# A change to a kernel

A Trainium2 kernel in raw Bass for eight cores. Each change is traced through the code before it is run; then its result is given, and at the end why.

## The inputs

From the reference program:

~~~python
kernel_name = 'mk_rec_standalone_d1_rec_r8_054f4d'
~~~

The reference program's inputs, by name, type and shape, before any split over the cores:

~~~text
r_sequence_ids: int32 [1024, 200]
r_retrieved_indices: int32 [1024, 50]
L0_rec_item_embeddings: float32 [12500, 512]
L0_rec_W_rec: float32 [512, 512]
L0_rec_b_rec: float32 [512]
L0_rec_gate_W: float32 [512, 1024]
L0_rec_gate_b: float32 [512]
L0_rec_proj_W: float32 [12500, 512]
L0_rec_proj_b: float32 [12500]
~~~

## The kernel

This version passes the check below.

~~~python
from contextlib import ExitStack
import concourse.bass as bass
from concourse import mybir
ACT = mybir.ActivationFunctionType
ALU = mybir.AluOpType
F32 = mybir.dt.float32
F32R = mybir.dt.float32r
BF16 = mybir.dt.bfloat16
I32 = mybir.dt.int32
U16 = mybir.dt.uint16
U8 = mybir.dt.uint8
FP8 = mybir.dt.float8e5
P = 128
CORES = 8
BATCH, SEQ, TOPK, ITEMS, HID = 1024, 200, 50, 12500, 512
ROWS = BATCH // CORES
KT = HID // P
HI = -(-(ITEMS + 1) // P)
TILE_HIST, TILE_RETR = SEQ // 2, TOPK // 2
TILE_IDS = TILE_HIST + TILE_RETR
LO_WORDS, HI_WORDS = P // 2, HI // 2
RETR_WEIGHT = 256
FP8_ONE, FP8_RETR_WEIGHT = 0x3C, 0x5C
NO_ITEM = 63 << 8
SIDE, DUP = 4, 4
GROUP_ROWS = 4 * [24] + [16, 8, 8]
GROUP_FIRST = [sum(GROUP_ROWS[:g]) for g in range(len(GROUP_ROWS))]
GROUPS, G = len(GROUP_ROWS), max(GROUP_ROWS)
ONEHOTS = 4
ACT_GROUPS = (0, 1, 2, 3, 5)
TABLE_ROWS = 8
TABLE_SPANS = [(g, r, min(r + TABLE_ROWS, GROUP_FIRST[g] + GROUP_ROWS[g]))
               for g in range(GROUPS) for r in range(GROUP_FIRST[g], GROUP_FIRST[g] + GROUP_ROWS[g], TABLE_ROWS)]
TABLES = len(TABLE_SPANS)
TABLE_SLOTS = 3
FIRST_TILES = 12
LATE_TABLES = range(TABLES - TABLE_SLOTS, TABLES)
WARM_UP, BETWEEN, KEEP_BUSY = 31, {0: 4, 1: 4, 2: 4}, 3
NCOL = 512
NBLK = -(-ITEMS // NCOL)
LAST_COLS = ITEMS - (NBLK - 1) * NCOL
BIAS_P, BIAS_N = NBLK, NCOL
QUARTERS = 4
QUARTER = P // QUARTERS
BIAS_COLS = NBLK // QUARTERS * NCOL + LAST_COLS
E_UNITS = HI // 2
W_UNITS = NBLK * KT // 2
UNITS = E_UNITS + W_UNITS
RAW, EXTRA, PARTS = 16, 8, 4
TAIL = 3
COUNT_AT = 2
BIAS_STORE, BIAS_LOAD = 20, 36
GATE_AFTER = RAW - 1
EARLY_SPLITS, SPLIT_AT = 1, 0
STAGE = 3
STORES = [sum(i % STAGE == s for i in list(range(NBLK // 2)) + [NBLK // 2 - 1, NBLK // 2]) for s in range(STAGE)]
assert NBLK % QUARTERS == 1 and ROWS == P and TILE_IDS <= P and HI % 2 == 0 and TAIL < PARTS
assert SEQ < RETR_WEIGHT and TOPK < RETR_WEIGHT
assert 4 * EXTRA * 2 * HID + 2 * (BIAS_COLS + 3 * BIAS_N) <= 2 * G * ONEHOTS * 2 * (LO_WORDS + HI_WORDS)
EARLY = (2 * 2 * G * ONEHOTS * (LO_WORDS + HI_WORDS) + 2 * (LO_WORDS + SIDE * HI_WORDS + P + DUP * 2 * ROWS)
         + (2 * 4 + 5 * 2) * 2 * ROWS + 2 * HI * ROWS)
SPARE = EARLY - 4 * (EXTRA * 2 * HID + STAGE * 2 * NCOL + 2 * HID + 5 * KT * ROWS) - 2 * (BIAS_COLS + 3 * BIAS_N)
def group_tables(g):
    return [i for i in range(TABLES) if TABLE_SPANS[i][0] == g]
def act_fixes(g):
    return sum(h <= g for h in ACT_GROUPS)
def block_cols(n):
    return NCOL if n < NBLK - 1 else LAST_COLS
def raw_slot(u):
    if u < E_UNITS:
        return u % RAW
    w = (u - E_UNITS) % (RAW + EXTRA)
    return RAW + w if w < EXTRA else (E_UNITS + w - EXTRA) % RAW
def raw_before(u):
    return next((v for v in range(u - 1, -1, -1) if raw_slot(v) == raw_slot(u)), None)
def raw_loads(u):
    return sum(raw_slot(v) == raw_slot(u) for v in range(u + 1))
def load_order():
    units = list(range(UNITS))
    return units[:GATE_AFTER + 1] + ["gate"] + units[GATE_AFTER + 1:]
def build(nc, ids, emb, w_rec, b_rec, w_gate, b_gate, w_proj, b_proj, out):
    bias_dram = nc.dram_tensor("bias_dram", (3, BIAS_P * BIAS_N), BF16, kind="Internal").ap()
    with ExitStack() as ctx:
        def sb(name, shape, dt, stack=ctx):
            return stack.enter_context(nc.sbuf_tensor(name, shape, dt))
        def sem(name):
            return ctx.enter_context(nc.semaphore(name))
        raw = sb("raw", [P, RAW, 2 * HID], F32)
        high = sb("high", [P, PARTS, 2 * HID], F32R)
        low = sb("low", [P, PARTS, 2 * HID], F32R)
        weight = sb("weight", [P, PARTS, 2, 2, ROWS], F32R)
        ident = sb("ident", [P, P], F32)
        ones = sb("ones", [P, P], BF16)
        brec_sb = sb("brec_sb", [P, KT], F32)
        bgate_sb = sb("bgate_sb", [P, KT], F32)
        bias_sb = sb("bias_sb", [P, BIAS_N], F32)
        row_i = sb("row_i", [P, 1], I32)
        is_hist = sb("is_hist", [P, 1], F32)
        is_retr = sb("is_retr", [P, 1], F32)
        wrap = sb("wrap", [P, 1], F32)
        bad_hist = sb("bad_hist", [P, 1], F32)
        word_factor = sb("word_factor", [P, 1], F32)
        word_shift = sb("word_shift", [P, 1], F32)
        length = sb("length", [P, 1], F32)
        recip = sb("recip", [P, 1], F32)
        sigmoid_out = sb("sigmoid_out", [P, 1], F32)
        with ExitStack() as early:
            lo_word = sb("lo_word", [P, ONEHOTS, 2 * G, LO_WORDS], U16, early)
            hi_word = sb("hi_word", [P, ONEHOTS, 2 * G // SIDE, HI_WORDS, SIDE], U16, early)
            lo_ramp = sb("lo_ramp", [P, LO_WORDS], U16, early)
            hi_ramp = sb("hi_ramp", [P, HI_WORDS, SIDE], U16, early)
            column = sb("column", [P, P], U16, early)
            lo_runs = sb("lo_runs", [P, 2 * ROWS, DUP], U16, early)
            raw_ids = sb("raw_ids", [P, 2 * ROWS], I32, early)
            from_end = sb("from_end", [P, 2 * ROWS], F32, early)
            no_item = sb("no_item", [P, 2 * ROWS], BF16, early)
            mask = sb("mask", [P, 2, ROWS], BF16, early)
            item = sb("item", [P, 2 * ROWS], U16, early)
            lo_id = sb("lo_id", [P, 2 * ROWS], U16, early)
            hi_id = sb("hi_id", [P, 2 * ROWS], U16, early)
            counts = sb("counts", [P, HI, ROWS], U16, early)
        with ExitStack() as later:
            raw_extra = sb("raw_extra", [P, EXTRA, 2 * HID], F32, later)
            bias_row = sb("bias_row", [P, BIAS_COLS], BF16, later)
            bias_part = sb("bias_part", [P, 3, BIAS_N], BF16, later)
            stage = sb("stage", [P, STAGE, 2 * NCOL], F32, later)
            pooled = sb("pooled", [P, HID], F32, later)
            retr = sb("retr", [P, HID], F32, later)
            pooled_t = sb("pooled_t", [P, KT, ROWS], F32, later)
            retr_t = sb("retr_t", [P, KT, ROWS], F32, later)
            user = sb("user", [P, KT, ROWS], F32, later)
            gate = sb("gate", [P, KT, ROWS], F32, later)
            mix = sb("mix", [P, KT, ROWS], F32, later)
            sb("spare", [P, SPARE // 4], F32, later)
            wgate_sb = sb("wgate_sb", [P, 2 * KT, HID], F32, later)
            wrec_sb = sb("wrec_sb", [P, KT, HID], F32, later)
        mix_high, mix_low = (weight[:, slot, :, :, :].rearrange("p t w b -> p (t w) b") for slot in (0, 1))
        psum = ctx.enter_context(nc.psum_tensor("psum", [P, 8, 512], F32))
        hist_sum, retr_sum = psum[:, 0, :], psum[:, 1, :]
        table = psum[:, 2:8, :].rearrange("p (s c) (d n) -> p s (c d) n", s=TABLE_SLOTS, d=TABLE_ROWS // 2)
        valid_count = psum[:, 2, 0:1]
        pooled_turn = psum[:, 2:4, 0:2 * P].rearrange("p h (k b) -> p h k b", k=2)
        retr_turn = psum[:, 4, :].rearrange("p (k b) -> p k b", k=KT)
        user_sum = [psum[:, bank, 0:ROWS] for bank in (5, 6, 7, 0)]
        gate_sum = [psum[:, bank, 0:ROWS] for bank in (1, 2, 3, 4)]
        logits = [psum[:, bank, 0:NCOL] for bank in (5, 6, 7, 0, 1, 2, 3, 4)]
        def raw_of(u):
            s = raw_slot(u)
            return raw[:, s, :] if s < RAW else raw_extra[:, s - RAW, :]
        def width(u):
            return 2 * HID if u < E_UNITS else 2 * block_cols((u - E_UNITS) // 2)
        def cols_of(g):
            return slice(2 * GROUP_FIRST[g], 2 * (GROUP_FIRST[g] + GROUP_ROWS[g]))
        def sets_of(g):
            return 2 * GROUP_ROWS[g] // SIDE
        lo_bytes = lo_word.rearrange("p s c w -> p (s c w)").bitcast(FP8)\
            .rearrange("p (s c v) -> p s c v", s=ONEHOTS, v=P)
        hi_bytes = hi_word.rearrange("p s h j r -> p (s h j r)").bitcast(FP8)\
            .rearrange("p (s h j r c) -> p s h j r c", s=ONEHOTS, h=2 * G // SIDE, r=SIDE, c=2)
        count_bytes = counts.bitcast(U8).rearrange("p h (b c) -> p h c b", c=2)
        ids_loaded = sem("ids_loaded")
        small_loaded = sem("small_loaded")
        raw_loaded = [sem(f"raw_loaded{s}") for s in range(RAW + EXTRA)]
        weights_loaded = sem("weights_loaded")
        bias_stored = sem("bias_stored")
        bias_loaded = sem("bias_loaded")
        stored = [sem(f"stored{s}") for s in range(STAGE)]
        ramps_ready = sem("ramps_ready")
        dve_step = sem("dve_step")
        mask_ready = sem("mask_ready")
        lo_split = sem("lo_split")
        lo_spread = sem("lo_spread")
        hi_compared = sem("hi_compared")
        lo_compared = sem("lo_compared")
        late_hi_ready = sem("late_hi_ready")
        hi_ready = sem("hi_ready")
        lo_ready = sem("lo_ready")
        table_ready = sem("table_ready")
        table_taken = sem("table_taken")
        rest_taken = sem("rest_taken")
        count_ready = sem("count_ready")
        length_ready = sem("length_ready")
        bias_ready = sem("bias_ready")
        high_ready = sem("high_ready")
        low_ready = sem("low_ready")
        hist_weight_ready = sem("hist_weight_ready")
        retr_weight_ready = sem("retr_weight_ready")
        early_weight_ready = sem("early_weight_ready")
        unit_used = sem("unit_used")
        hist_done = sem("hist_done")
        pooled_ready = sem("pooled_ready")
        pooled_turned = sem("pooled_turned")
        pooled_t_ready = sem("pooled_t_ready")
        retr_ready = sem("retr_ready")
        retr_turned = sem("retr_turned")
        retr_t_ready = sem("retr_t_ready")
        user_done = sem("user_done")
        user_ready = sem("user_ready")
        gate_done = sem("gate_done")
        gate_ready = sem("gate_ready")
        mix_whole = sem("mix_whole")
        mix_high_ready = sem("mix_high_ready")
        mix_low_ready = sem("mix_low_ready")
        block_taken = sem("block_taken")
        block = ctx.enter_context(nc.Block())
        @block.sync
        def _(sp):
            def load_unit(u):
                before = raw_before(u)
                if before is not None:
                    sp.wait_ge(low_ready, before + 1)
                elif raw_slot(u) >= RAW:
                    sp.wait_ge(unit_used, 1)
                src = emb[u] if u < E_UNITS else w_proj[u - E_UNITS]
                sp.dma_start(raw_of(u)[:, 0:width(u)], src[:, 0:width(u)]).then_inc(raw_loaded[raw_slot(u)], 16)
            sp.dma_start(raw_ids[:, :], ids).then_inc(ids_loaded, 16)
            sp.wait_ge(ids_loaded, 16)
            for step in load_order():
                if step == "gate":
                    sp.dma_start(wgate_sb[:, :, :], w_gate).then_inc(weights_loaded, 16)
                    sp.dma_start(wrec_sb[:, :, :], w_rec).then_inc(weights_loaded, 16)
                else:
                    load_unit(step)
                    if step == RAW - 1:
                        sp.dma_start(brec_sb[:, :], b_rec).then_inc(small_loaded, 16)
                        sp.dma_start(bgate_sb[:, :], b_gate).then_inc(small_loaded, 16)
                        sp.dma_start(bias_sb[0:BIAS_P, :], b_proj).then_inc(small_loaded, 16)
        @block.gpsimd
        def _(pool):
            nc.gpsimd.iota(row_i[:, :], pattern=[[0, 1]], base=0, channel_multiplier=1).then_inc(ramps_ready, 1)
            nc.gpsimd.memset(ones[:, :], 1.0).then_inc(ramps_ready, 1)
            nc.gpsimd.iota(hi_ramp[:, :, :], pattern=[[2 * P, HI_WORDS], [0, SIDE]], base=P,
                           channel_multiplier=0).then_inc(ramps_ready, 1)
            nc.gpsimd.iota(lo_ramp[:, :], pattern=[[2, LO_WORDS]], base=1, channel_multiplier=0)\
                .then_inc(ramps_ready, 1)
            nc.gpsimd.iota(column[:, :], pattern=[[1, P]], base=0, channel_multiplier=0).then_inc(ramps_ready, 1)
        @block.scalar
        def _(act):
            def spread_lo(cols):
                nc.scalar.activation(lo_runs[:, cols, :],
                                     lo_id[:, cols].unsqueeze(2).broadcast_to([P, cols.stop - cols.start, DUP]),
                                     ACT.Copy).then_inc(lo_spread, 1)
            def take_table(i):
                _, first, stop = TABLE_SPANS[i]
                tiles = FIRST_TILES if i in LATE_TABLES else HI
                act.wait_ge(table_ready, i + 1)
                nc.scalar.activation(
                    counts[:, 0:tiles, first:stop],
                    table[:, i % TABLE_SLOTS, 0:stop - first, 0:tiles].rearrange("p b h -> p h b"),
                    ACT.Copy).then_inc(table_taken, 1)
            def take_rest(i):
                _, first, stop = TABLE_SPANS[i]
                nc.scalar.activation(
                    counts[:, FIRST_TILES:HI, first:stop],
                    table[:, i % TABLE_SLOTS, 0:stop - first, FIRST_TILES:HI].rearrange("p b h -> p h b"),
                    ACT.Copy).then_inc(rest_taken, 1)
            def hi_onehots(g):
                act.wait_ge(hi_compared, g + 1)
                words = hi_word[:, g % ONEHOTS, 0:sets_of(g)]
                nc.scalar.activation(words, words, ACT.Relu, scale=word_factor[:, :], bias=word_shift[:, :])\
                    .then_inc(hi_ready, 1)
            def retr_weight(u):
                nc.scalar.activation(weight[:, u % PARTS, :, 1, :], count_bytes[:, 2 * u:2 * u + 2, 1, :],
                                     ACT.Copy).then_inc(retr_weight_ready, 1)
            def split_high(u):
                act.wait_ge(raw_loaded[raw_slot(u)], 16 * raw_loads(u))
                if u >= PARTS:
                    act.wait_ge(unit_used, u - PARTS + 1)
                nc.scalar.activation(high[:, u % PARTS, 0:width(u)], raw_of(u)[:, 0:width(u)],
                                     ACT.Copy).then_inc(high_ready, 1)
            def store_bias():
                act.wait_ge(bias_ready, 1)
                act.dma_start(bias_dram.rearrange("j (p n) -> p j n", p=BIAS_P),
                              bias_part[0:BIAS_P, :, :]).then_inc(bias_stored, 16)
            def load_bias():
                act.wait_ge(bias_stored, 16)
                whole = bias_dram[:, 0:(NBLK - 1) * NCOL].rearrange("j (n c) -> j n c", c=NCOL)
                for r in range(QUARTERS):
                    act.dma_start(bias_row[QUARTER * r:QUARTER * r + 3, 0:NBLK // QUARTERS * NCOL],
                                  whole[:, r::QUARTERS, :]).then_inc(bias_loaded, 16)
                act.dma_start(bias_row[0:3, NBLK // QUARTERS * NCOL:], bias_dram[:, (NBLK - 1) * NCOL:ITEMS])\
                    .then_inc(bias_loaded, 16)
            def mix_top(o):
                act.wait_ge(mix_whole, o + 1)
                nc.scalar.activation(mix_high[:, o, :], mix[:, o, :], ACT.Copy).then_inc(mix_high_ready, 1)
            def take_logits(n):
                s, half = n // 2 % STAGE, n % 2
                act.wait_ge(unit_used, E_UNITS + (n + 1) * KT // 2)
                if n // 2 >= STAGE and half == 0:
                    act.wait_ge(stored[s], 16 * (n // 2 // STAGE))
                nc.scalar.activation(stage[:, s, half * NCOL:half * NCOL + block_cols(n)], logits[n % 8][:, 0:block_cols(n)],
                                     ACT.Copy).then_inc(block_taken, 1)
            def store(first, blocks):
                s = first // 2 % STAGE
                act.wait_ge(block_taken, first + blocks)
                half, cols = first % 2, sum(block_cols(n) for n in range(first, first + blocks))
                act.dma_start(out[:, first * NCOL:first * NCOL + cols],
                              stage[:, s, half * NCOL:half * NCOL + cols]).then_inc(stored[s], 16)
            act.wait_ge(ramps_ready, 2)
            nc.scalar.activation(sigmoid_out[:, :], ones[:, 0:1], ACT.Sigmoid)
            act.wait_ge(lo_split, 1)
            spread_lo(cols_of(0))
            spread_lo(slice(cols_of(0).stop, 2 * ROWS))
            for g in range(GROUPS):
                if g in ACT_GROUPS:
                    hi_onehots(g)
                if g > 0:
                    for i in group_tables(g - 1):
                        take_table(i)
                if g == SPLIT_AT:
                    for u in range(EARLY_SPLITS):
                        split_high(u)
            for i in group_tables(GROUPS - 1):
                take_table(i)
            act.wait_ge(table_taken, TABLES)
            for u in range(E_UNITS):
                if u == FIRST_TILES // 2:
                    act.wait_ge(rest_taken, TABLE_SLOTS)
                if u >= EARLY_SPLITS:
                    split_high(u)
                    retr_weight(u)
                if 1 <= u <= TABLE_SLOTS:
                    take_rest(LATE_TABLES[u - 1])
                if u == BIAS_STORE:
                    store_bias()
                if u == BIAS_LOAD:
                    load_bias()
            split_high(E_UNITS)
            for half in range(2):
                act.wait_ge(pooled_turned, half + 1)
                nc.scalar.activation(pooled_t[:, 2 * half:2 * half + 2, :], pooled_turn[:, half, :, :],
                                     ACT.Copy).then_inc(pooled_t_ready, 1)
            act.wait_ge(unit_used, E_UNITS)
            nc.scalar.activation(retr[:, :], retr_sum, ACT.Copy, scale=1.0 / TOPK).then_inc(retr_ready, 1)
            act.wait_ge(small_loaded, 48)
            for o in range(KT):
                act.wait_ge(user_done, o + 1)
                nc.scalar.activation(user[:, o, :], user_sum[o], ACT.Identity,
                                     bias=brec_sb[:, o:o + 1]).then_inc(user_ready, 1)
                if o == 1:
                    act.wait_ge(retr_turned, 1)
                    nc.scalar.activation(retr_t[:, :, :], retr_turn, ACT.Copy).then_inc(retr_t_ready, 1)
            for u in range(1, PARTS):
                split_high(E_UNITS + u)
            for o in range(KT):
                act.wait_ge(gate_done, o + 1)
                nc.scalar.activation(gate[:, o, :], gate_sum[o], ACT.Sigmoid,
                                     bias=bgate_sb[:, o:o + 1]).then_inc(gate_ready, 1)
                if o > 0:
                    mix_top(o - 1)
            mix_top(KT - 1)
            for n in range(NBLK):
                for w in (2 * n + PARTS, 2 * n + PARTS + 1):
                    if w < W_UNITS:
                        split_high(E_UNITS + w)
                    if w == 2 * n + PARTS and n >= 2 and n % 2 == 0 and n < NBLK - 1:
                        store(n - 2, 2)
                take_logits(n)
                if n >= NBLK - 3:
                    store(n, 1)
            for s in range(STAGE):
                act.wait_ge(stored[s], 16 * STORES[s])
        @block.vector
        def _(dve):
            steps = [0]
            def then(ins):
                steps[0] += 1
                ins.then_inc(dve_step, 1)
                dve.wait_ge(dve_step, steps[0])
            def find_items():
                dve.wait_ge(ids_loaded, 16)
                nc.vector.tensor_scalar(from_end[:, :], raw_ids[:, :], 0.0, wrap[:, :], ALU.is_lt, ALU.mult)\
                    .then_inc(dve_step, 1)
                nc.vector.tensor_scalar(no_item[:, :], raw_ids[:, :], 0.0, bad_hist[:, :], ALU.is_equal, ALU.mult)
                steps[0] += 1
                dve.wait_ge(dve_step, steps[0])
                then(nc.vector.scalar_tensor_tensor(raw_ids[:, :], raw_ids[:, :], is_retr[:, :], from_end[:, :],
                                                    ALU.add, ALU.add))
                then(nc.vector.scalar_tensor_tensor(item[:, :], raw_ids[:, :], float(ITEMS), no_item[:, :],
                                                    ALU.min, ALU.max))
            def split_items():
                nc.vector.tensor_scalar(lo_id[:, :], item[:, :], P - 1, None, ALU.bitwise_and).then_inc(lo_split, 1)
                then(nc.vector.tensor_scalar(hi_id[:, :], item[:, :], -P & 0x3FFF, None, ALU.bitwise_and))
            def count_ids():
                nc.vector.tensor_scalar(mask[:, :, :].rearrange("p t (s r) -> p s t r", r=SIDE),
                                        raw_ids[:, :].rearrange("p (s t r) -> p s t r", t=2, r=SIDE),
                                        0.0, None, ALU.not_equal).then_inc(mask_ready, 1)
            def compare_hi(g):
                if g >= ONEHOTS:
                    dve.wait_ge(table_ready, group_tables(g - ONEHOTS)[-1] + 1)
                shape = [P, sets_of(g), HI_WORDS, SIDE]
                ids = hi_id[:, cols_of(g)].rearrange("p (s r) -> p s r", r=SIDE)
                nc.vector.tensor_tensor(hi_word[:, g % ONEHOTS, 0:sets_of(g)],
                                        hi_ramp[:, :, :].unsqueeze(1).broadcast_to(shape),
                                        ids.unsqueeze(2).broadcast_to(shape), ALU.bitwise_xor)\
                    .then_inc(hi_compared, 1)
            def compare_lo(g):
                dve.wait_ge(lo_spread, 1 if g == 0 else 2)
                cols = cols_of(g)
                shape = [P, cols.stop - cols.start, LO_WORDS // DUP, DUP]
                nc.vector.tensor_tensor(
                    lo_word[:, g % ONEHOTS, 0:cols.stop - cols.start, :].rearrange("p c (a b) -> p c a b", b=DUP),
                    lo_ramp[:, :].rearrange("p (a b) -> p a b", b=DUP).unsqueeze(1).broadcast_to(shape),
                    lo_runs[:, cols, :].unsqueeze(2).broadcast_to(shape), ALU.bitwise_xor).then_inc(lo_compared, 1)
            def hi_onehots(g):
                dve.wait_ge(hi_compared, g + 1)
                words = hi_word[:, g % ONEHOTS, 0:sets_of(g)]
                nc.vector.tensor_scalar(words, words, word_factor[:, :], word_shift[:, :], ALU.mult, ALU.add)\
                    .then_inc(late_hi_ready, 1)
            def lo_onehots(g):
                dve.wait_ge(lo_compared, g + 1)
                words = lo_word[:, g % ONEHOTS, 0:2 * GROUP_ROWS[g], :]
                nc.vector.tensor_scalar(words, words, float(-255 * FP8_ONE), float(FP8_ONE << 8), ALU.mult, ALU.add)\
                    .then_inc(lo_ready, 1)
            def hist_weight(u):
                if u >= PARTS:
                    dve.wait_ge(high_ready, u + 1)
                nc.vector.tensor_copy(weight[:, u % PARTS, :, 0, :], count_bytes[:, 2 * u:2 * u + 2, 0, :])\
                    .then_inc(hist_weight_ready, 1)
            def split_low(u):
                dve.wait_ge(high_ready, u + 1)
                nc.vector.tensor_tensor(low[:, u % PARTS, 0:width(u)], raw_of(u)[:, 0:width(u)],
                                        high[:, u % PARTS, 0:width(u)].bitcast(F32), ALU.subtract)\
                    .then_inc(low_ready, 1)
            def split_bias():
                dve.wait_ge(small_loaded, 48)
                whole, parts = bias_sb[0:BIAS_P, :], bias_part[0:BIAS_P, :, :]
                then(nc.vector.tensor_copy(parts[:, 0, :], whole))
                then(nc.vector.tensor_tensor(whole, whole, parts[:, 0, :], ALU.subtract))
                then(nc.vector.tensor_copy(parts[:, 1, :], whole))
                then(nc.vector.tensor_tensor(whole, whole, parts[:, 1, :], ALU.subtract))
                nc.vector.tensor_copy(parts[:, 2, :], whole).then_inc(bias_ready, 1)
            dve.wait_ge(ramps_ready, 1)
            then(nc.vector.tensor_scalar(is_hist[:, :], row_i[:, :], float(TILE_HIST), None, ALU.is_lt))
            then(nc.vector.tensor_scalar(wrap[:, :], is_hist[:, :], float(-ITEMS), float(ITEMS), ALU.mult, ALU.add))
            nc.vector.tensor_scalar(is_retr[:, :], is_hist[:, :], -1.0, 1.0, ALU.mult, ALU.add)
            nc.vector.tensor_scalar(bad_hist[:, :], is_hist[:, :], float(NO_ITEM), None, ALU.mult)
            then(nc.vector.tensor_scalar(word_shift[:, :], is_hist[:, :], float((FP8_ONE - FP8_RETR_WEIGHT) << 8),
                                         float(FP8_RETR_WEIGHT << 8), ALU.mult, ALU.add))
            then(nc.vector.tensor_scalar(word_factor[:, :], word_shift[:, :], -255 / 256 / P, None, ALU.mult))
            find_items()
            split_items()
            dve.wait_ge(ramps_ready, 4)
            compare_hi(0)
            for g in range(GROUPS):
                compare_lo(g)
                if g not in ACT_GROUPS:
                    hi_onehots(g)
                if g + 1 < GROUPS:
                    compare_hi(g + 1)
                lo_onehots(g)
            for u in range(EARLY_SPLITS):
                split_low(u)
            dve.wait_ge(table_taken, TABLES)
            for u in range(E_UNITS):
                if u == FIRST_TILES // 2:
                    dve.wait_ge(rest_taken, TABLE_SLOTS)
                hist_weight(u)
                if u < EARLY_SPLITS:
                    nc.vector.tensor_copy(weight[:, u % PARTS, :, 1, :], count_bytes[:, 2 * u:2 * u + 2, 1, :])\
                        .then_inc(early_weight_ready, 1)
                else:
                    split_low(u)
                if u == COUNT_AT:
                    count_ids()
                    dve.wait_ge(ramps_ready, 5)
                    nc.vector.tensor_tensor(ident[:, :], column[:, :], row_i[:, :].broadcast_to([P, P]),
                                            ALU.is_equal)
                if u == COUNT_AT + 4:
                    dve.wait_ge(count_ready, 1)
                    then(nc.vector.tensor_scalar(length[:, :], valid_count, 1.0, None, ALU.max))
                    nc.vector.reciprocal(recip[:, :], length[:, :]).then_inc(length_ready, 1)
                if u == BIAS_STORE - 4:
                    split_bias()
            dve.wait_ge(hist_done, 1)
            dve.wait_ge(length_ready, 1)
            for half in range(2):
                cols = slice(half * HID // 2, (half + 1) * HID // 2)
                nc.vector.tensor_scalar(pooled[:, cols], hist_sum[:, cols], recip[:, :], None, ALU.mult)\
                    .then_inc(pooled_ready, 1)
            split_low(E_UNITS)
            dve.wait_ge(retr_t_ready, 1)
            for o in range(KT):
                dve.wait_ge(user_ready, o + 1)
                nc.vector.tensor_tensor(mix[:, o, :], user[:, o, :], retr_t[:, o, :], ALU.subtract)\
                    .then_inc(dve_step, 1)
            steps[0] += KT
            split_low(E_UNITS + 1)
            split_low(E_UNITS + 2)
            dve.wait_ge(dve_step, steps[0])
            def mix_rest(o):
                dve.wait_ge(mix_high_ready, o + 1)
                nc.vector.tensor_tensor(mix_low[:, o, :], mix[:, o, :], mix_high[:, o, :].bitcast(F32), ALU.subtract)\
                    .then_inc(mix_low_ready, 1)
            for o in range(KT):
                dve.wait_ge(gate_ready, o + 1)
                then(nc.vector.tensor_tensor(mix[:, o, :], mix[:, o, :], gate[:, o, :], ALU.mult))
                nc.vector.tensor_tensor(mix[:, o, :], mix[:, o, :], retr_t[:, o, :], ALU.add).then_inc(mix_whole, 1)
                if o > 0:
                    mix_rest(o - 1)
            mix_rest(KT - 1)
            for u in range(E_UNITS + PARTS - 1, UNITS):
                split_low(u)
        @block.tensor
        def _(pe):
            def make_tables(g):
                pe.wait_ge(lo_ready, g + 1)
                if g in ACT_GROUPS:
                    pe.wait_ge(hi_ready, act_fixes(g))
                else:
                    pe.wait_ge(late_hi_ready, g + 1 - act_fixes(g))
                for i in group_tables(g):
                    if i >= TABLE_SLOTS:
                        pe.wait_ge(table_taken, i - TABLE_SLOTS + 1)
                    for row in range(*TABLE_SPANS[i][1:]):
                        b, j = row - GROUP_FIRST[g], row - TABLE_SPANS[i][1]
                        for t in range(2):
                            half, r = 2 * (b // SIDE) + t, b % SIDE
                            last = nc.tensor.matmul(table[:, i % TABLE_SLOTS, j, 0:HI],
                                                    lo_bytes[0:TILE_IDS, g % ONEHOTS, half * SIDE + r, :],
                                                    hi_bytes[0:TILE_IDS, g % ONEHOTS, half, :, r, :],
                                                    start=t == 0, stop=t == 1)
                    last.then_inc(table_ready, 1)
            def sum_part(u, which, part):
                to = (hist_sum, retr_sum)[which]
                for t in range(2):
                    tile = 2 * u + t
                    last = nc.tensor.matmul(to, weight[:, u % PARTS, t, which, :],
                                            part[:, u % PARTS, t * HID:(t + 1) * HID],
                                            start=tile == 0 and part is high, stop=tile == HI - 1 and part is low)
                return last
            def wait_retr_weight(u):
                if u < EARLY_SPLITS:
                    pe.wait_ge(early_weight_ready, u + 1)
                else:
                    pe.wait_ge(retr_weight_ready, u - EARLY_SPLITS + 1)
            def sum_retr(u):
                wait_retr_weight(u)
                sum_part(u, 1, high)
                sum_part(u, 1, low).then_inc(unit_used, 1)
            def add_bias(first):
                for n in range(first, NBLK if first + QUARTERS == NBLK - 1 else first + QUARTERS):
                    if n >= len(logits):
                        pe.wait_ge(block_taken, n - len(logits) + 1)
                    rows = slice(QUARTER * (n % QUARTERS), QUARTER * (n % QUARTERS) + 3)
                    col = n // QUARTERS * NCOL
                    nc.tensor.matmul(logits[n % 8][:, 0:block_cols(n)], ones[rows, :],
                                     bias_row[rows, col:col + block_cols(n)], start=True, stop=False)
            def keep_busy(times):
                for _ in range(times):
                    nc.tensor.matmul(hist_sum.rearrange("p (a b) -> p a b", b=P), ones[:, :],
                                     ones[:, :].unsqueeze(1).broadcast_to([P, HID // P, P]), start=True, stop=True)
            pe.wait_ge(ramps_ready, 2)
            keep_busy(WARM_UP)
            for g in range(GROUPS):
                make_tables(g)
                keep_busy(BETWEEN.get(g, 0))
            keep_busy(KEEP_BUSY)
            pe.wait_ge(table_taken, TABLES)
            for u in range(E_UNITS - TAIL):
                pe.wait_ge(high_ready, u + 1)
                pe.wait_ge(hist_weight_ready, u + 1)
                sum_part(u, 0, high)
                wait_retr_weight(u)
                sum_part(u, 1, high)
                pe.wait_ge(low_ready, u + 1)
                sum_part(u, 0, low)
                sum_part(u, 1, low).then_inc(unit_used, 1)
                if u == COUNT_AT + 2:
                    pe.wait_ge(mask_ready, 1)
                    pe.wait_ge(rest_taken, TABLE_SLOTS)
                    nc.tensor.matmul(valid_count, mask[0:TILE_HIST, 0, :], ones[0:TILE_HIST, 0:1], start=True, stop=False)
                    nc.tensor.matmul(valid_count, mask[0:TILE_HIST, 1, :], ones[0:TILE_HIST, 0:1], start=False, stop=True)\
                        .then_inc(count_ready, 1)
            for u in range(E_UNITS - TAIL, E_UNITS):
                pe.wait_ge(high_ready, u + 1)
                pe.wait_ge(hist_weight_ready, u + 1)
                sum_part(u, 0, high)
                pe.wait_ge(low_ready, u + 1)
                last = sum_part(u, 0, low)
            last.then_inc(hist_done, 1)
            for u in range(E_UNITS - TAIL, E_UNITS - 1):
                sum_retr(u)
            for k in range(KT):
                pe.wait_ge(pooled_ready, k // 2 + 1)
                last = nc.tensor.transpose(pooled_turn[:, k // 2, k % 2, :], pooled[:, k * P:(k + 1) * P], ident[:, :])
                if k % 2 == 1:
                    last.then_inc(pooled_turned, 1)
            sum_retr(E_UNITS - 1)
            pe.wait_ge(weights_loaded, 32)
            pe.wait_ge(pooled_t_ready, 2)
            for o in range(KT):
                for k in range(KT):
                    last = nc.tensor.matmul(user_sum[o], wrec_sb[:, k, o * P:(o + 1) * P], pooled_t[:, k, :],
                                            start=k == 0, stop=k == KT - 1)
                last.then_inc(user_done, 1)
                if o == 0:
                    pe.wait_ge(retr_ready, 1)
                    for k in range(KT):
                        last = nc.tensor.transpose(retr_turn[:, k, :], retr[:, k * P:(k + 1) * P], ident[:, :])
                    last.then_inc(retr_turned, 1)
            pe.wait_ge(retr_t_ready, 1)
            for o in range(KT):
                for k in range(KT):
                    nc.tensor.matmul(gate_sum[o], wgate_sb[:, KT + k, o * P:(o + 1) * P], retr_t[:, k, :],
                                     start=k == 0, stop=False)
            for o in range(KT):
                for k in range(KT):
                    if o == 0:
                        pe.wait_ge(user_ready, k + 1)
                    last = nc.tensor.matmul(gate_sum[o], wgate_sb[:, k, o * P:(o + 1) * P], user[:, k, :],
                                            start=False, stop=k == KT - 1)
                last.then_inc(gate_done, 1)
            pe.wait_ge(bias_loaded, 16 * (QUARTERS + 1))
            add_bias(0)
            for n in range(NBLK):
                if n % QUARTERS == QUARTERS // 2 and n + QUARTERS // 2 < NBLK - 1:
                    add_bias(n + QUARTERS // 2)
                cols, to = block_cols(n), logits[n % 8][:, 0:block_cols(n)]
                for k in range(KT):
                    u, t = E_UNITS + (n * KT + k) // 2, k % 2
                    if n == 0:
                        pe.wait_ge(mix_high_ready, k + 1)
                    pe.wait_ge(low_ready, u + 1)
                    w_high, w_low = (part[:, u % PARTS, t * cols:(t + 1) * cols] for part in (high, low))
                    nc.tensor.matmul(to, mix_high[:, k, :], w_high, start=False, stop=False)
                    nc.tensor.matmul(to, mix_high[:, k, :], w_low, start=False, stop=False)
                    if n == 0:
                        pe.wait_ge(mix_low_ready, k + 1)
                    last = nc.tensor.matmul(to, mix_low[:, k, :], w_high, start=False, stop=k == KT - 1)
                    if t == 1:
                        last.then_inc(unit_used, 1)
def kernel(**inputs):
    import numpy as np
    import concourse.bacc as bacc
    from concourse.bass_utils import run_bass_kernel_spmd
    x = {k: np.asarray(v) for k, v in inputs.items()}
    seq, retr = x["r_sequence_ids"], x["r_retrieved_indices"]
    ids = np.zeros((2, P, BATCH), seq.dtype)
    ids[:, :TILE_HIST] = seq.T.reshape(2, TILE_HIST, BATCH)
    ids[:, TILE_HIST:TILE_IDS] = retr.T.reshape(2, TILE_RETR, BATCH)
    ids = ids.reshape(2, P, CORES, ROWS // SIDE, SIDE).transpose(2, 1, 3, 0, 4).reshape(CORES, P, 2 * ROWS)
    emb = x["L0_rec_item_embeddings"]
    emb_p = np.zeros((HI * P, HID), emb.dtype)
    emb_p[0] = emb[0]
    emb_p[1:1 + ITEMS] = emb
    emb_p = np.ascontiguousarray(emb_p.reshape(E_UNITS, 2, P, HID).transpose(0, 2, 1, 3)).reshape(E_UNITS, P, 2 * HID)
    w_rec = np.ascontiguousarray(x["L0_rec_W_rec"].T.reshape(KT, P, HID).transpose(1, 0, 2))
    w_gate = np.ascontiguousarray(x["L0_rec_gate_W"].T.reshape(2 * KT, P, HID).transpose(1, 0, 2))
    w_t = x["L0_rec_proj_W"].T.reshape(2, 2, P, ITEMS).transpose(0, 2, 1, 3)
    w_proj = np.zeros((W_UNITS, P, 2 * NCOL), w_t.dtype)
    for n in range(NBLK):
        cols = block_cols(n)
        w_proj[2 * n:2 * n + 2, :, :2 * cols] = w_t[..., n * NCOL:n * NCOL + cols].reshape(2, P, 2 * cols)
    b_proj = np.zeros((BIAS_P, BIAS_N), x["L0_rec_proj_b"].dtype)
    b_proj.reshape(-1)[:ITEMS] = x["L0_rec_proj_b"]
    shared = {
        "emb": emb_p, "w_rec": w_rec,
        "b_rec": np.ascontiguousarray(x["L0_rec_b_rec"].reshape(KT, P).T), "w_gate": w_gate,
        "b_gate": np.ascontiguousarray(x["L0_rec_gate_b"].reshape(KT, P).T), "w_proj": w_proj,
        "b_proj": b_proj,
    }
    arrays = [{"ids": np.ascontiguousarray(ids[c]), **shared} for c in range(CORES)]
    nc = bacc.Bacc("TRN2", target_bir_lowering=False, num_devices=CORES)
    args = [nc.dram_tensor(n, a.shape, mybir.dt.from_np(a.dtype), kind="ExternalInput").ap()
            for n, a in arrays[0].items()]
    out = nc.dram_tensor("logits", (ROWS, ITEMS), F32, kind="ExternalOutput").ap()
    build(nc, *args, out)
    r = run_bass_kernel_spmd(nc, arrays, core_ids=list(range(CORES)))
    return np.concatenate([r.results[c]["logits"] for c in range(CORES)], axis=0)
~~~

## The check

Each version is built for the chip and then run in the instruction-level simulator with its race detector on. The run must end, and the outputs must be finite and agree with the reference within bounds. A version can fail by a data race, a semaphore race, a deadlock, NaN or inf, wrong values, a read of memory that it has not written, or a refusal by the build. The simulator fills memory that was never written with NaN and refuses most reads of bytes that still belong to an earlier tile.

## Change 1, to the kernel above

~~~diff
--- before.py
+++ after.py
@@ -35,7 +35,7 @@
 TABLE_SLOTS = 3
 FIRST_TILES = 12
 LATE_TABLES = range(TABLES - TABLE_SLOTS, TABLES)
-WARM_UP, BETWEEN, KEEP_BUSY = 31, {0: 4, 1: 4, 2: 4}, 3
+WARM_UP, BETWEEN, KEEP_BUSY = 31, {0: 4, 1: 4, 2: 4}, 2
 NCOL = 512
 NBLK = -(-ITEMS // NCOL)
 LAST_COLS = ITEMS - (NBLK - 1) * NCOL
@@ -52,13 +52,15 @@
 BIAS_STORE, BIAS_LOAD = 20, 36
 GATE_AFTER = RAW - 1
 EARLY_SPLITS, SPLIT_AT = 1, 0
+EARLY_UNITS = 2
+LATE_ROW = TABLE_SPANS[TABLES - TABLE_SLOTS][1]
 STAGE = 3
 STORES = [sum(i % STAGE == s for i in list(range(NBLK // 2)) + [NBLK // 2 - 1, NBLK // 2]) for s in range(STAGE)]
 assert NBLK % QUARTERS == 1 and ROWS == P and TILE_IDS <= P and HI % 2 == 0 and TAIL < PARTS
 assert SEQ < RETR_WEIGHT and TOPK < RETR_WEIGHT
 assert 4 * EXTRA * 2 * HID + 2 * (BIAS_COLS + 3 * BIAS_N) <= 2 * G * ONEHOTS * 2 * (LO_WORDS + HI_WORDS)
 EARLY = (2 * 2 * G * ONEHOTS * (LO_WORDS + HI_WORDS) + 2 * (LO_WORDS + SIDE * HI_WORDS + P + DUP * 2 * ROWS)
-         + (2 * 4 + 5 * 2) * 2 * ROWS + 2 * HI * ROWS)
+         + (3 * 4 + 5 * 2) * 2 * ROWS + 2 * HI * ROWS)
 SPARE = EARLY - 4 * (EXTRA * 2 * HID + STAGE * 2 * NCOL + 2 * HID + 5 * KT * ROWS) - 2 * (BIAS_COLS + 3 * BIAS_N)
 def group_tables(g):
     return [i for i in range(TABLES) if TABLE_SPANS[i][0] == g]
@@ -113,6 +115,7 @@
             lo_runs = sb("lo_runs", [P, 2 * ROWS, DUP], U16, early)
             raw_ids = sb("raw_ids", [P, 2 * ROWS], I32, early)
             from_end = sb("from_end", [P, 2 * ROWS], F32, early)
+            row_of = sb("row_of", [P, 2 * ROWS], I32, early)
             no_item = sb("no_item", [P, 2 * ROWS], BF16, early)
             mask = sb("mask", [P, 2, ROWS], BF16, early)
             item = sb("item", [P, 2 * ROWS], U16, early)
@@ -167,6 +170,8 @@
         stored = [sem(f"stored{s}") for s in range(STAGE)]
         ramps_ready = sem("ramps_ready")
         dve_step = sem("dve_step")
+        bad_ready = sem("bad_ready")
+        no_item_ready = sem("no_item_ready")
         mask_ready = sem("mask_ready")
         lo_split = sem("lo_split")
         lo_spread = sem("lo_spread")
@@ -202,6 +207,7 @@
         mix_high_ready = sem("mix_high_ready")
         mix_low_ready = sem("mix_low_ready")
         block_taken = sem("block_taken")
+        last_half_taken = sem("last_half_taken")
         block = ctx.enter_context(nc.Block())
         @block.sync
         def _(sp):
@@ -234,6 +240,10 @@
             nc.gpsimd.iota(lo_ramp[:, :], pattern=[[2, LO_WORDS]], base=1, channel_multiplier=0)\
                 .then_inc(ramps_ready, 1)
             nc.gpsimd.iota(column[:, :], pattern=[[1, P]], base=0, channel_multiplier=0).then_inc(ramps_ready, 1)
+            pool.wait_ge(bad_ready, 1)
+            pool.wait_ge(ids_loaded, 16)
+            nc.gpsimd.tensor_scalar(no_item[:, :], raw_ids[:, :], 0.0, bad_hist[:, :], ALU.is_equal, ALU.mult)\
+                .then_inc(no_item_ready, 1)
         @block.scalar
         def _(act):
             def spread_lo(cols):
@@ -288,11 +298,14 @@
                 act.wait_ge(unit_used, E_UNITS + (n + 1) * KT // 2)
                 if n // 2 >= STAGE and half == 0:
                     act.wait_ge(stored[s], 16 * (n // 2 // STAGE))
-                nc.scalar.activation(stage[:, s, half * NCOL:half * NCOL + block_cols(n)], logits[n % 8][:, 0:block_cols(n)],
+                cols = block_cols(n) if n < NBLK - 1 else LAST_COLS // 2
+                nc.scalar.activation(stage[:, s, half * NCOL:half * NCOL + cols], logits[n % 8][:, 0:cols],
                                      ACT.Copy).then_inc(block_taken, 1)
             def store(first, blocks):
                 s = first // 2 % STAGE
                 act.wait_ge(block_taken, first + blocks)
+                if first + blocks == NBLK:
+                    act.wait_ge(last_half_taken, 1)
                 half, cols = first % 2, sum(block_cols(n) for n in range(first, first + blocks))
                 act.dma_start(out[:, first * NCOL:first * NCOL + cols],
                               stage[:, s, half * NCOL:half * NCOL + cols]).then_inc(stored[s], 16)
@@ -318,6 +331,7 @@
                     act.wait_ge(rest_taken, TABLE_SLOTS)
                 if u >= EARLY_SPLITS:
                     split_high(u)
+                if u >= EARLY_UNITS:
                     retr_weight(u)
                 if 1 <= u <= TABLE_SLOTS:
                     take_rest(LATE_TABLES[u - 1])
@@ -369,14 +383,11 @@
                 dve.wait_ge(dve_step, steps[0])
             def find_items():
                 dve.wait_ge(ids_loaded, 16)
-                nc.vector.tensor_scalar(from_end[:, :], raw_ids[:, :], 0.0, wrap[:, :], ALU.is_lt, ALU.mult)\
-                    .then_inc(dve_step, 1)
-                nc.vector.tensor_scalar(no_item[:, :], raw_ids[:, :], 0.0, bad_hist[:, :], ALU.is_equal, ALU.mult)
-                steps[0] += 1
-                dve.wait_ge(dve_step, steps[0])
-                then(nc.vector.scalar_tensor_tensor(raw_ids[:, :], raw_ids[:, :], is_retr[:, :], from_end[:, :],
+                then(nc.vector.tensor_scalar(from_end[:, :], raw_ids[:, :], 0.0, wrap[:, :], ALU.is_lt, ALU.mult))
+                then(nc.vector.scalar_tensor_tensor(row_of[:, :], raw_ids[:, :], is_retr[:, :], from_end[:, :],
                                                     ALU.add, ALU.add))
-                then(nc.vector.scalar_tensor_tensor(item[:, :], raw_ids[:, :], float(ITEMS), no_item[:, :],
+                dve.wait_ge(no_item_ready, 1)
+                then(nc.vector.scalar_tensor_tensor(item[:, :], row_of[:, :], float(ITEMS), no_item[:, :],
                                                     ALU.min, ALU.max))
             def split_items():
                 nc.vector.tensor_scalar(lo_id[:, :], item[:, :], P - 1, None, ALU.bitwise_and).then_inc(lo_split, 1)
@@ -412,6 +423,8 @@
                 words = lo_word[:, g % ONEHOTS, 0:2 * GROUP_ROWS[g], :]
                 nc.vector.tensor_scalar(words, words, float(-255 * FP8_ONE), float(FP8_ONE << 8), ALU.mult, ALU.add)\
                     .then_inc(lo_ready, 1)
+            def both_weights(u, rows):
+                return nc.vector.tensor_copy(weight[:, u % PARTS, :, :, rows], count_bytes[:, 2 * u:2 * u + 2, :, rows])
             def hist_weight(u):
                 if u >= PARTS:
                     dve.wait_ge(high_ready, u + 1)
@@ -434,7 +447,8 @@
             then(nc.vector.tensor_scalar(is_hist[:, :], row_i[:, :], float(TILE_HIST), None, ALU.is_lt))
             then(nc.vector.tensor_scalar(wrap[:, :], is_hist[:, :], float(-ITEMS), float(ITEMS), ALU.mult, ALU.add))
             nc.vector.tensor_scalar(is_retr[:, :], is_hist[:, :], -1.0, 1.0, ALU.mult, ALU.add)
-            nc.vector.tensor_scalar(bad_hist[:, :], is_hist[:, :], float(NO_ITEM), None, ALU.mult)
+            nc.vector.tensor_scalar(bad_hist[:, :], is_hist[:, :], float(NO_ITEM), None, ALU.mult)\
+                .then_inc(bad_ready, 1)
             then(nc.vector.tensor_scalar(word_shift[:, :], is_hist[:, :], float((FP8_ONE - FP8_RETR_WEIGHT) << 8),
                                          float(FP8_RETR_WEIGHT << 8), ALU.mult, ALU.add))
             then(nc.vector.tensor_scalar(word_factor[:, :], word_shift[:, :], -255 / 256 / P, None, ALU.mult))
@@ -449,18 +463,18 @@
                 if g + 1 < GROUPS:
                     compare_hi(g + 1)
                 lo_onehots(g)
-            for u in range(EARLY_SPLITS):
-                split_low(u)
+            dve.wait_ge(table_taken, TABLES - TABLE_SLOTS)
+            for u in range(EARLY_UNITS):
+                both_weights(u, slice(0, LATE_ROW))
             dve.wait_ge(table_taken, TABLES)
+            for u in range(EARLY_UNITS):
+                both_weights(u, slice(LATE_ROW, ROWS)).then_inc(early_weight_ready, 1)
             for u in range(E_UNITS):
                 if u == FIRST_TILES // 2:
                     dve.wait_ge(rest_taken, TABLE_SLOTS)
-                hist_weight(u)
-                if u < EARLY_SPLITS:
-                    nc.vector.tensor_copy(weight[:, u % PARTS, :, 1, :], count_bytes[:, 2 * u:2 * u + 2, 1, :])\
-                        .then_inc(early_weight_ready, 1)
-                else:
-                    split_low(u)
+                if u >= EARLY_UNITS:
+                    hist_weight(u)
+                split_low(u)
                 if u == COUNT_AT:
                     count_ids()
                     dve.wait_ge(ramps_ready, 5)
@@ -501,6 +515,11 @@
             mix_rest(KT - 1)
             for u in range(E_UNITS + PARTS - 1, UNITS):
                 split_low(u)
+            dve.wait_ge(unit_used, UNITS)
+            dve.wait_ge(block_taken, NBLK - 1)
+            s, n = (NBLK - 1) // 2 % STAGE, NBLK - 1
+            nc.vector.tensor_copy(stage[:, s, LAST_COLS // 2:LAST_COLS], logits[n % 8][:, LAST_COLS // 2:LAST_COLS])\
+                .then_inc(last_half_taken, 1)
         @block.tensor
         def _(pe):
             def make_tables(g):
@@ -530,10 +549,7 @@
                                             start=tile == 0 and part is high, stop=tile == HI - 1 and part is low)
                 return last
             def wait_retr_weight(u):
-                if u < EARLY_SPLITS:
-                    pe.wait_ge(early_weight_ready, u + 1)
-                else:
-                    pe.wait_ge(retr_weight_ready, u - EARLY_SPLITS + 1)
+                pe.wait_ge(retr_weight_ready, u - EARLY_UNITS + 1)
             def sum_retr(u):
                 wait_retr_weight(u)
                 sum_part(u, 1, high)
@@ -557,9 +573,18 @@
                 keep_busy(BETWEEN.get(g, 0))
             keep_busy(KEEP_BUSY)
             pe.wait_ge(table_taken, TABLES)
-            for u in range(E_UNITS - TAIL):
+            for u in range(EARLY_UNITS):
                 pe.wait_ge(high_ready, u + 1)
-                pe.wait_ge(hist_weight_ready, u + 1)
+                pe.wait_ge(early_weight_ready, u + 1)
+                sum_part(u, 0, high)
+                sum_part(u, 1, high)
+            for u in range(EARLY_UNITS):
+                pe.wait_ge(low_ready, u + 1)
+                sum_part(u, 0, low)
+                sum_part(u, 1, low).then_inc(unit_used, 1)
+            for u in range(EARLY_UNITS, E_UNITS - TAIL):
+                pe.wait_ge(high_ready, u + 1)
+                pe.wait_ge(hist_weight_ready, u - EARLY_UNITS + 1)
                 sum_part(u, 0, high)
                 wait_retr_weight(u)
                 sum_part(u, 1, high)
@@ -574,7 +599,7 @@
                         .then_inc(count_ready, 1)
             for u in range(E_UNITS - TAIL, E_UNITS):
                 pe.wait_ge(high_ready, u + 1)
-                pe.wait_ge(hist_weight_ready, u + 1)
+                pe.wait_ge(hist_weight_ready, u - EARLY_UNITS + 1)
                 sum_part(u, 0, high)
                 pe.wait_ge(low_ready, u + 1)
                 last = sum_part(u, 0, low)
~~~

### Trace

1. The hunks, in order.
 - `KEEP_BUSY` goes from 3 to 2: fewer matmuls into bank 0.
 - `EARLY_UNITS = 2` and `LATE_ROW` are new; `EARLY` gains 4*2*ROWS bytes.
 - `row_of` is a new I32 tile in the early stack.
 - New semaphores are `bad_ready`, `no_item_ready` and `last_half_taken`.
 - The `no_item` computation moves to GpSimd.
 - `take_logits` copies only 106 columns of block 24, and the last `store` waits on `last_half_taken`.
 - ACT's `retr_weight` starts at unit 2.
 - `find_items` writes `row_of` in place of `raw_ids`.
 - `both_weights` fills weights of units 0 and 1 in two row ranges; `split_low(0)` moves later.
 - DVE copies the second half of block 24 into `stage`.
 - PE handles units 0 and 1 as highs first, then lows, and its weight waits are renumbered.

2. Space. HI=98, HI_WORDS=49 and LO_WORDS=64. EARLY = 43392 + 2824 + 22*256 = 5632 + 25088 = 76936 bytes. The later tiles before `spare` take 59392 + 9640 = 69032, so SPARE = 7904. With `wgate_sb` and `wrec_sb` (24576) the stack is 101512. The fixed tiles are 65536+16384+16384+8192+512+256+2048+32+40 = 109384. The total is 210896, against about 208 KiB usable by the Trainium skill's SBUF page. Padding the ten 4-byte tiles to 32 bytes adds 280, and a few more paddings add under 150. It fits. The EARLY formula includes `row_of`, so the weight DMAs still land past the early tiles.

3. Is `no_item` valid on GpSimd? It reads `raw_ids` and `bad_hist`, both SBUF, with one pointer scalar. `pool.wait_ge(bad_ready, 1)` covers `bad_hist`, and `pool.wait_ge(ids_loaded, 16)` covers the ids. 16128 = 63*256 is exact in bf16. DVE no longer writes `raw_ids`, so the two engines only read it. `dve.wait_ge(no_item_ready, 1)` precedes the reader.

4. Does the mask survive the switch to `row_of`? For history partitions `wrap` = -12500+12500 = 0 and `is_retr` = 0, so the old in-place value equalled the raw id. The count matmuls read only `mask[0:TILE_HIST...]`. `item` reads `row_of` after its `then`. Values are unchanged.

5. Tables. The spans are 3*4+2+1+1 = 16, so late ones are 13, 14, 15, and `TABLE_SPANS[13][1]` = 104. The wait for `table_taken` >= 13 covers tables 0..12, rows 0..103. Units 0 and 1 use tiles 0..3, below FIRST_TILES=12. Meanwhile ACT may write counts rows 104 and up: distinct u16 elements, so bytes 0..207 of each 256-byte row are not touched. The second call waits for 16 and covers rows 104..127. Both operands have shape [128,2,2,rows]. The increment sits on the second copy of each unit, behind the first copies in DVE's FIFO.

6. Counters. `hist_weight(2)` gives `hist_weight_ready` 1, and PE waits u-2+1 = 1. At u=25 both are 24; at u=48 both are 47. `retr_weight(2)` gives 1 in the same way. `early_weight_ready` reaches 2 for u=1. `split_high(4)` waits `unit_used` 1, which follows the low product of unit 0; by then `weight` slot 0 is free. `hist_weight(4)` waits `high_ready` 5, implying the same.

7. Can the new PE order deadlock? PE needs `high_ready` 2 before any low product. ACT issues `split_high(1)` after `table_taken` 16, needing only raw data. DVE then gives `low_ready` 1 and 2. Unit 16's load waits `low_ready` 1, which still arrives. The count at u=4 needs mask (DVE u=2) and `rest_taken` 3 (ACT u=3). No cycle. `start` is set only by tile 0's high product in each of banks 0 and 1, so the accumulation holds.

8. The final copy on the DVE, bytes in `stage`. NBLK=25, so n=24, s = 12 % 3 = 0, and the write is `stage[:, 0, 106:212]`. The previous user of slot 0 is pair 9: `store(18, 2)` issued at n=20 reads `stage[:, 0, 0:1024]`, which contains those columns. What says that DMA has finished? ACT has `act.wait_ge(stored[s], 16 * (n // 2 // STAGE))` = 64 inside `take_logits(24)`; pairs 0, 3, 6, 9 supply the four 16s. DVE has only `dve.wait_ge(unit_used, UNITS)` and `dve.wait_ge(block_taken, NBLK - 1)`.

9. Do those two imply `stored[0]` >= 64? `block_taken` 24 is raised by block 23's copy, before ACT reaches the wait in `take_logits(24)`. Pair 10 waits `stored[1]` and pair 11 waits `stored[2]`, other semaphores. `unit_used` 99 comes from PE, whose matmuls depend on splits and `block_taken`, not on `stored`. No path runs from pair 9's completion to the DVE write. Per the Trainium skill's DMA page, only the full increment shows that a DMA has finished, and issue does not. Write against DMA read is unordered on every schedule in the dependency sense.

10. The same copy in PSUM. `logits[24 % 8]` is bank 5. ACT's copy reads columns 0..105 of bank 5 after `unit_used` 99; DVE reads columns 106..211 of bank 5 after the same value and `block_taken` 24. ACT's own copy gives `block_taken` 25, which DVE does not await. The Trainium skill's PSUM page states that a ScalarE read and a VectorE read of one bank and quadrant collide even on disjoint columns. These two become ready almost together, so this is a second fault.

11. The final `store(24, 1)` waits `block_taken` 25 and `last_half_taken` 1, so output columns are written before it reads them; PE's totals are 49 + 50 = 99, so no hang appears.

12. The weight reshuffle, the GpSimd move and the space hold. The final DVE copy lacks any order against pair 9's store from the same stage slot, and shares bank 5 with ACT's copy. Both are unordered accesses; the forecast is a data race reported at the tail of the kernel.

Verdict before the run: it fails with a data race (chance of passing: 4 in 100).

### Result

The version failed with a data race.

~~~text
PsumBankConflict: PSUM bank conflict (core 0): DVE READ(psum) and the earlier Activation READ(psum) both use PSUM bank 5, partitions 0-31, and nothing orders them: the earlier instruction is Activation instruction #233 and engine DVE is only synchronized with Activation instructions through #231.
Prior Instruction I-771 : ACT Activation wait:S[stored0]>=64 out=[dt.float32@stage_set:[[3072, 128], [1, 106]]] in=[dt.float32@psum_set+2560:[[4096, 128], [1, 106]], 0, 1, 0] func=ActivationFunctionType.Copy  update:S[block_taken]++1
Current Instruction I-1199 : DVE TensorCopy wait:S[block_taken]>=24 out=[dt.float32@stage_set+106:[[3072, 128], [1, 106]]] in=[dt.float32@psum_set+2666:[[4096, 128], [1, 106]]]  update:S[last_half_taken]++1
~~~

## Trying a fix

Step 10 found it: I-771 is ACT's copy of block 24, I-1199 the DVE's, both reading bank 5. The DVE's `block_taken` >= 24 stops at block 23's copy. Count 25 orders I-771 first and, through its `stored0` >= 64, also cures step 9's `stage` overwrite.

~~~diff
--- before.py
+++ after.py
@@ -517,5 +517,5 @@
                 split_low(u)
             dve.wait_ge(unit_used, UNITS)
-            dve.wait_ge(block_taken, NBLK - 1)
+            dve.wait_ge(block_taken, NBLK)
             s, n = (NBLK - 1) // 2 % STAGE, NBLK - 1
             nc.vector.tensor_copy(stage[:, s, LAST_COLS // 2:LAST_COLS], logits[n % 8][:, LAST_COLS // 2:LAST_COLS])\
~~~

Count 25 comes only from ACT's copy of block 24, so the DVE read follows it, and pair 9's store is complete by then. ACT's copy waits for nothing from the DVE, and `last_half_taken` is awaited only afterwards, so no cycle arises. The two halves stay split but run one after the other. Space is unchanged. The remaining risk is a value fault that the first report hid; the retraced counts and offsets show none. Chance of passing: 93 in 100.

The patched version passed the check.

The run confirms that awaiting `block_taken` 25 clears the reported conflict; the patched version was not run on a chip. It cures the fault and gives up the overlap of the two copies. Overlap would need the two reads to lie in different banks, or in different 32-partition quadrants of bank 5, and the DVE's write ordered after `stored[0]` 64. "ACT's copy waits for nothing from the DVE" is false: `unit_used` 99 needs DVE's `low_ready`, though not its copy.

## Why change 1 failed

The deciding rule is on the Trainium skill's PSUM page: two engines on one bank and quadrant collide, ScalarE read against VectorE read included, even on disjoint columns. That page measured an error status and mostly wrong data, so a chip would be harmed whenever the copies overlap, which is likely since both become ready about together. Before the change ACT alone read block 24, and it awaited the `stage` slot's earlier stores itself.

The trace in hindsight. Step 10 decided it. The trace ranked it second, behind the stage write of steps 8 and 9, which the message does not name. That write is a real gap by the code, but no run shows it alone.

Step 9 is false in "not on `stored`": the splits of units 48 and 49 of the projection weights stand behind ACT's `take_logits(18)`, which waits for `stored[0]` 48. The value 64 is not carried, so its conclusion holds.

The patched version settles that the tiles fit in SBUF and, in the simulator, the weight reshuffle, the GpSimd `no_item` and the renumbered waits, all of which it keeps; it does not confirm the exact sum of 210896 bytes.

To carry over. When a change splits the evacuation of one PSUM bank between ScalarE and VectorE and both read the same 32-partition quadrant, check that one engine's read waits for the other's, even where the columns are disjoint. Check too that the engine newly writing a staging slot is ordered after the slot's earlier store, by its own wait or through an engine that waited.
